# A change to a kernel

A Trainium2 kernel in raw Bass. Each change is traced through the code before it is run; then its result is given, and at the end why.

## The inputs

From the reference program:

~~~python
kernel_name = 'mk_xattn_seq_d2_seqx_r8_7bf2e2'
~~~

The reference program's inputs, by name, type and shape:

~~~text
x: float32 [4, 512, 160]
ctx_768: float32 [4, 77, 96]
L0_xattn_Wq: float32 [160, 160]
L0_xattn_Wk: float32 [96, 160]
L0_xattn_Wv: float32 [96, 160]
L0_xattn_Wq_ca: float32 [4, 160]
L0_xattn_Wk_ca: float32 [96, 160]
L0_xattn_Wv_ca: float32 [96, 160]
L0_xattn_Wout: float32 [160, 160]
L0_xattn_b_out: float32 [160]
L1_xattn_g1: float32 [160]
L1_xattn_be1: float32 [160]
L1_xattn_wq1: float32 [160, 1280]
L1_xattn_wk1: float32 [160, 1280]
L1_xattn_wv1: float32 [160, 1280]
L1_xattn_wo1: float32 [1280, 160]
L1_xattn_bo1: float32 [160]
L1_xattn_g2: float32 [160]
L1_xattn_be2: float32 [160]
L1_xattn_wq2: float32 [160, 1280]
L1_xattn_wk2: float32 [96, 1280]
L1_xattn_wv2: float32 [96, 1280]
L1_xattn_wo2: float32 [1280, 160]
L1_xattn_bo2: float32 [160]
L1_xattn_g3: float32 [160]
L1_xattn_be3: float32 [160]
L1_xattn_w_ff1: float32 [160, 1280]
L1_xattn_b_ff1: float32 [1280]
L1_xattn_w_ff2: float32 [640, 160]
L1_xattn_b_ff2: float32 [160]
~~~

## The kernel

This version passes the check below. Parts that the changes do not touch are left out, as marked.

~~~python
from contextlib import ExitStack
import numpy as np
import concourse.bass as bass
from concourse import mybir
F32 = mybir.dt.float32
F32R = mybir.dt.float32r
ALU = mybir.AluOpType
ACT = mybir.ActivationFunctionType
AX_X = mybir.AxisListType.X
B, S, D = 4, 512, 160
P = 128
QT = S // P
DT = D - P
SK, CTX = 77, 96
# ... lines 15 to 20 left out
INNER = H1 * HD
NPAIR = H1 // 2
DFF = 640
NF = DFF // P
# ... lines 25 to 27 left out
class Signal:
    def __init__(self, ctx, nc, name, per, credit=0, step=1):
        self.sem = ctx.enter_context(nc.semaphore(name))
        self.per, self.credit, self.step = per, credit, step
    def at(self, b, k):
        return (b * self.per + (k + 1) + self.credit) * self.step
def over_batches(eng, body):
    for b in range(B):
        body(b, b < B - 1)
class NormStore:
    def __init__(self, ctx, nc, x):
        self.x = x
        name = "ln_"
        sb = lambda n, s, d=F32: ctx.enter_context(nc.sbuf_tensor(name + n, s, d))
        self.hat = sb("hat", [P, QT, D])
        self.full = sb("full", [P, S])
        self.full_tail = sb("full_tail", [DT, S])
        self.hi, self.lo, self.tail = sb("y_hi", [P, S], F32R), sb("y_lo", [P, S], F32R), sb("y_tail", [3 * DT, S], F32R)
        self.stats = sb("stats", [P, QT, 6])
        self.moments = sb("moments", [P, QT, 2])
        self.veps = sb("veps", [P, QT])
        self.half = sb("half", [P, QT])
        self.eps = sb("eps", [P, QT])
        self.rstd = sb("rstd", [P, QT])
        sig = lambda n, per, credit=0: Signal(ctx, nc, name + n, per, credit)
        self.s_stats = sig("stats_made", QT)
        self.s_noted = ctx.enter_context(nc.semaphore(name + "stats_noted"))
        self.s_moments = sig("moments_made", QT)
        self.s_half = sig("constants_set", 2)
        self.s_veps = sig("veps_made", 1)
        self.s_rstd = sig("rstd_made", 1)
        self.s_hat = sig("hat_made", QT)
        self.s_turned = sig("turned", 2, 2)
        self.s_full = sig("full_made", 2, 2)
        self.s_hi = sig("hi_made", 3, 3)
        self.s_lo = sig("lo_made", 2, 2)
class Norm:
    def __init__(self, store, i, gain, shift):
        self.before, self.gain, self.shift = i * B, gain, shift
        self.x, self.hat, self.full, self.full_tail = store.x, store.hat, store.full, store.full_tail
        self.hi, self.lo, self.tail, self.stats = store.hi, store.lo, store.tail, store.stats
        self.moments, self.veps, self.half, self.eps = store.moments, store.veps, store.half, store.eps
        self.rstd, self.s_stats, self.s_noted, self.s_moments = store.rstd, store.s_stats, store.s_noted, store.s_moments
        self.s_half, self.s_veps, self.s_rstd, self.s_hat = store.s_half, store.s_veps, store.s_rstd, store.s_hat
        self.s_turned, self.s_full, self.s_hi, self.s_lo = store.s_turned, store.s_full, store.s_hi, store.s_lo
        self.second = None
# ... lines 74 to 98 left out
    def standardize(self, dve, b):
        dve.wait_ge(self.s_rstd.sem, self.s_rstd.at(self.before + b, 0))
        dve.wait_ge(self.s_turned.sem, self.s_turned.at(self.before + b, -1))
        for q in range(QT):
            dve.tensor_scalar(self.hat[:, q, :], self.x[:, bass.ds(b * QT + q, 1), :].rearrange("p a d -> p (a d)"),
                              self.moments[:, q, 0:1], self.rstd[:, q:q + 1], ALU.subtract, ALU.mult).then_inc(self.s_hat.sem, 1)
    def turn_main(self, pe, b, ident, bank, bank_free):
        pe.wait_ge(self.s_hat.sem, self.s_hat.at(self.before + b, QT - 1))
        bank_free()
        for q in range(QT):
            last = pe.transpose(bank[:, q * P:(q + 1) * P], self.hat[:, q, 0:P], ident[:])
        last.then_inc(self.s_turned.sem, 1)
    def turn_tail(self, pe, b, ident, bank, bank_free):
        bank_free()
        for q in range(QT):
            last = pe.transpose(bank[0:DT, q * P:(q + 1) * P], self.hat[:, q, P:D], ident[:])
        last.then_inc(self.s_turned.sem, 1)
    def turn(self, pe, b, ident, banks, bank_free):
        self.turn_main(pe, b, ident, banks[0], lambda: bank_free(0))
        self.turn_tail(pe, b, ident, banks[1], lambda: bank_free(1))
    def scale_main(self, act, b, bank):
# ... lines 120 to 122 left out
        act.activation(self.full[:], bank, ACT.Identity, bias=self.shift[:, 0:1], scale=self.gain[:, 0:1]).then_inc(self.s_full.sem, 1)
    def scale_tail(self, act, b, bank):
        act.wait_ge(self.s_turned.sem, self.s_turned.at(self.before + b, 1))
        act.activation(self.full_tail[:], bank[0:DT, :], ACT.Identity, bias=self.shift[0:DT, 1:2], scale=self.gain[0:DT, 1:2]).then_inc(self.s_full.sem, 1)
    def scale(self, act, b, banks):
        self.scale_main(act, b, banks[0])
        self.scale_tail(act, b, banks[1])
# ... lines 130 to 137 left out
    def scale_and_round(self, act, b, banks, operands_free):
        self.scale(act, b, banks)
# ... lines 140 to 162 left out
class Raw:
    def __init__(self, ctx, nc, name):
        self.main = ctx.enter_context(nc.sbuf_tensor(name + "main", [P, INNER], F32))
        self.tail = ctx.enter_context(nc.sbuf_tensor(name + "tail", [3 * DT, INNER], F32))
class Overlaid:
    def __init__(self, main, tail):
        self.main, self.tail = main, tail
class Split:
    LOADS, ROUNDED, REST = 4, 2, 2
    def __init__(self, ctx, nc, name):
        sb = lambda n, s: ctx.enter_context(nc.sbuf_tensor(name + n, s, F32R))
        self.hi, self.lo, self.tail = sb("hi", [P, INNER]), sb("lo", [P, INNER]), sb("tail", [3 * DT, INNER])
    @staticmethod
    def load(sp, w, raw, loaded):
        sp.dma_start(raw.main[:, :], w[0:P, :]).then_inc(loaded, 16)
        for r in range(3):
            sp.dma_start(raw.tail[r * DT:(r + 1) * DT, :], w[P:D, :]).then_inc(loaded, 16)
    def round(self, act, raw, c, rounded):
        act.copy(self.hi[:, c], raw.main[:, c]).then_inc(rounded, 1)
        act.copy(self.tail[:, c], raw.tail[:, c]).then_inc(rounded, 1)
    def rest(self, dve, raw, c, made):
        low = slice(2 * DT, 3 * DT)
        dve.tensor_tensor(self.lo[:, c], raw.main[:, c], self.hi[:, c].bitcast(F32), ALU.subtract).then_inc(made, 1)
        dve.tensor_tensor(self.tail[low, c], raw.tail[low, c], self.tail[low, c].bitcast(F32), ALU.subtract).then_inc(made, 1)
def selfattn(nc, x, ident, ln, next_ln, w_q, w_k, w_v, w_o, bias_o, banks):
    NU = NPAIR * QT
    ND = NU // 2
    LEAD = 2
    V_BUF = (0, 1, 2, 0, 1)
    V_BEFORE = (3 - 5, 4 - 5, 2 - 5, 0, 1)
    RING = 8
    LN_AT = 6
# ... lines 195 to 201 left out
    with ExitStack() as ctx:
        sb = lambda n, s, d=F32: ctx.enter_context(nc.sbuf_tensor("sa_" + n, s, d))
# ... lines 204 to 227 left out
        s_noted = ctx.enter_context(nc.semaphore("sa_inverse_noted"))
# ... lines 229 to 234 left out
        s_bias = sig("bias_added", 1)
        s_x = sig("x_updated", 2, 2)
        def following(b, more):
            return (ln, b + 1, b + 1) if more else (next_ln, b + 1, 0)
        def wait_turned_copied(eng, b, u, e):
            s = s_evac_act if e == 1 else s_evac
            eng.wait_ge(s.sem, s.at(b, u))
        block = ctx.enter_context(nc.Block())
        @block.tensor
        def _(pe):
            for s in (s_q, s_k, s_v, s_scores, s_turn, s_pv, s_o):
                pe.sem_inc(s.sem, s.credit)
            def project_q(b, j, bank=b_proj):
                ln.project(pe, bank, w_q, j * P).then_inc(s_q.sem, 1)
            def project_k(b, j, bank=b_proj):
                ln.project(pe, bank, w_k, j * P).then_inc(s_k.sem, 1)
            def project_v(b, j, bank=b_proj):
                for t in range(2):
                    last = ln.project_tokens(pe, bank[:, t * 2 * P:(t + 1) * 2 * P], w_v, j // 2 * 2 * P, j % 2 * 2 + t, 2 * P)
                last.then_inc(s_v.sem, 1)
            def next_q(b, j):
                if j == 0:
                    ln.ready(pe, b)
# ... lines 258 to 278 left out
            def turns(b, u):
# ... lines 280 to 282 left out
                for e in range(2):
                    if u == 0:
                        pe.wait_ge(s_x.sem, s_x.at(b, e - 2))
                    wait_turned_copied(pe, b, u - 1, e)
                    for q in range(QT):
                        last = pe.transpose(b_turn[e][:, q * P:(q + 1) * P], probs[:, j % 2, e, q, k * P:(k + 1) * P], ident[:])
# ... lines 289 to 301 left out
            def project_out(q, first, end):
                for j in range(first, end):
                    last = pe.matmul(b_turn[q // 2][:, q % 2 * D:(q % 2 + 1) * D], att[:, j, q * P:(q + 1) * P],
                                     w_o[:, j, :], start=(j == 0), stop=(j == NPAIR - 1))
                return last
            ln.ready(pe, 0)
# ... lines 308 to 322 left out
            def batch(b, more):
                for d in range(ND):
                    norm, _, nb = following(b, more)
# ... lines 326 to 330 left out
                    if d == TURN_MAIN:
                        norm.turn_main(pe, nb, ident, b_proj, lambda: pe.wait_ge(s_klo.sem, s_klo.at(b, d // 2 + 2)))
                    if d == TURN_TAIL:
                        norm.turn_tail(pe, nb, ident, b_proj, lambda: pe.wait_ge(s_klo.sem, s_klo.at(b, d // 2 + 2)))
                    turns(b, 2 * d)
                    if d == TURN_MAIN:
                        pe.wait_ge(norm.s_full.sem, norm.s_full.at(norm.before + nb, 0))
                    if d == TURN_TAIL:
                        pe.wait_ge(norm.s_full.sem, norm.s_full.at(norm.before + nb, 1))
# ... lines 340 to 356 left out
        @block.scalar
        def _(act):
            for s in (s_exp, s_att, s_evac_act):
                act.sem_inc(s.sem, s.credit)
            def operands_free(b):
                def wait(eng):
                    eng.wait_ge(s_k.sem, s_k.at(b, -1))
                return wait
            def round_q(b, j, bank=b_proj):
                act.wait_ge(s_q.sem, s_q.at(b, j))
                act.wait_ge(s_scores.sem, s_scores.at(b, QT * (j - 1) - 1))
                act.activation(q_parts[:, j % 2, 0, :], bank, ACT.Copy, scale=SCALE1).then_inc(s_qhi.sem, 1)
# ... lines 369 to 371 left out
            def exps(b, u):
# ... lines 373 to 376 left out
                for e in range(2):
                    act.activation(probs[:, j % 2, e, q, :], b_scores[u % 2][:, e, :], ACT.Exp, bias=negmax[:, u % RING, e:e + 1],
# ... lines 379 to 396 left out
            def batch(b, more):
                for d in range(ND):
                    norm, _, nb = following(b, more)
                    if d == ROUND_AT:
                        norm.round(act, nb, operands_free(b + 1))
                    over(exps, b, 2 * (d + LEAD), NU, more)
                    if d == TURN_MAIN:
                        norm.scale_main(act, nb, b_proj)
                    if d == TURN_TAIL:
                        norm.scale_tail(act, nb, b_proj)
# ... lines 407 to 417 left out
        @block.vector
        def _(dve):
            for s in (s_qlo, s_klo, s_vsb, s_evac, s_x):
                dve.sem_inc(s.sem, s.credit)
            def operands_free(b):
                def wait(eng):
                    eng.wait_ge(s_k.sem, s_k.at(b, -1))
# ... lines 425 to 446 left out
            def update(b):
                for half in range(2):
# ... lines 449 to 452 left out
                    dve.tensor_tensor(xt, b_turn[half][:, 0:2 * D], xt, ALU.add).then_inc(s_x.sem, 1)
# ... lines 454 to 468 left out
            def batch(b, more):
                for d in range(ND):
                    norm, _, nb = following(b, more)
                    m = 2 * (d + LEAD)
                    over(maxima, b, m, NU, more)
                    if d == ROUND_AT:
                        norm.remainder(dve, nb, operands_free(b + 1))
# ... lines 476 to 486 left out
                    if d == LN_AT:
                        norm.statistics(dve, nb)
                    if d == LN_AT + 1:
                        norm.standardize(dve, nb)
                update(b)
            over_batches(dve, batch)
        @block.gpsimd
        def _(pool):
            def scale(b, u):
                j, q = divmod(u, QT)
                pool.wait_ge(s_inv.sem, s_inv.at(b, u))
                pool.sem_inc(s_noted, 1)
                for e in range(2):
                    pool.tensor_scalar(probs[:, j % 2, e, q, :], probs[:, j % 2, e, q, :], inverse[:, u % RING, e:e + 1], 1.0,
                                       ALU.mult, ALU.mult).then_inc(s_norm.sem, 1)
            def add_bias(b):
                pool.wait_ge(ln.s_hat.sem, ln.s_hat.at(ln.before + b, QT - 1))
                xt = x[:, bass.ds(b * QT, QT), :]
                pool.tensor_tensor(xt, xt, bias_o[:].unsqueeze(1).broadcast_to([P, QT, D]), ALU.add).then_inc(s_bias.sem, 1)
            add_bias(0)
            for u in range(2 * LEAD):
                scale(0, u)
            def batch(b, more):
                for d in range(ND):
                    m = 2 * (d + LEAD)
                    over(scale, b, m, NU, more)
                    over(scale, b, m + 1, NU, more)
                    if d == LN_AT:
                        norm, _, nb = following(b, more)
                        norm.deviations(pool, nb)
                    if more and d == LN_AT + 2:
                        add_bias(b + 1)
            over_batches(pool, batch)
def adapter(nc, t, x, ident, ctx_t, banks, splits, later, next_ln):
    w = lambda n: t["L0_xattn_" + n]
    with ExitStack() as ctx:
        sb = lambda n, s, d=F32: ctx.enter_context(nc.sbuf_tensor("ad_" + n, s, d))
        sig = lambda n, per, credit=0, step=1: Signal(ctx, nc, "ad_" + n, per, credit, step)
        N1 = 4
        HC = H0 * HP
# ... lines 527 to 558 left out
        columns = lambda b: bass.ds(b * (INNER // B), INNER // B)
# ... lines 560 to 562 left out
        s_in, s_xrest, s_w, s_wq, s_wo, s_raw, s_later = (ctx.enter_context(nc.semaphore(f"ad_{n}_loaded")) for n in
                                                          ("first_x", "other_x", "weights", "wq", "out_weights", "raw", "later"))
        s_rounded = sig("weights_rounded", Split.ROUNDED * len(splits))
        s_rest = sig("weights_rest", Split.REST * len(splits))
        s_zero = ctx.enter_context(nc.semaphore("ad_cleared"))
        s_zero_diag = ctx.enter_context(nc.semaphore("ad_diagonals_cleared"))
        s_ctx = sig("context_loaded", 2, 0, 16)
        s_noted = ctx.enter_context(nc.semaphore("ad_noted"))
        s_noted_pool = ctx.enter_context(nc.semaphore("ad_noted_pool"))
        s_noted_dve = ctx.enter_context(nc.semaphore("ad_noted_dve"))
# ... lines 573 to 582 left out
        s_kp = sig("k_projected", 1)
# ... lines 584 to 616 left out
        s_x = sig("x_updated", QT, QT)
        N_W, N_WO = 6, H0 + 2
        block = ctx.enter_context(nc.Block())
        @block.sync
        def _(sp):
# ... lines 622 to 626 left out
            sp.dma_start(ident[:], t["ident"]).then_inc(s_in, 16)
# ... lines 628 to 643 left out
            for (weight, parts), raw in zip(splits, raws):
                parts.load(sp, weight, raw, s_raw)
            for tile, src in later:
                sp.dma_start(tile, src).then_inc(s_later, 16)
            with sp.Fori(1, B) as b:
# ... lines 649 to 651 left out
            sp.wait_ge(s_later, 16 * len(later))
        @block.tensor
        def _(pe):
            for s in (s_turn1, s_pv1, s_turn, s_pv, s_add2, s_o):
                pe.sem_inc(s.sem, s.credit)
            next_ln.start_tensor(pe)
            pe.wait_ge(s_in, 32)
            def turn_inputs(b):
                pe.wait_ge(s_ctx.sem, s_ctx.at(b, 1))
                pe.transpose(banks[7][0:CTX, 0:SK], context[:], ident[0:SK, 0:SK]).then_inc(s_cturn.sem, 1)
                pe.wait_ge(s_pad.sem, s_pad.at(b, 0))
                for g in range(G):
                    for q in range(QT):
                        last = pe.transpose(banks[2 + g][:, q * P:(q + 1) * P], x_pad[:, q, g * HG:(g + 1) * HG, :].rearrange("p h c -> p (h c)"), ident[:])
                    last.then_inc(s_xturn.sem, 1)
            def project_context(b):
# ... lines 668 to 675 left out
                last.then_inc(s_kp.sem, 1)
# ... lines 677 to 689 left out
            def batch(b, more):
# ... lines 691 to 700 left out
                def scores(q):
                    if q == 0:
                        pe.wait_ge(s_q.sem, s_q.at(b, G - 1))
                        pe.wait_ge(s_kd.sem, s_kd.at(b, 2 * HG - 1))
                        pe.wait_ge(s_x.sem, s_x.at(b, -1))
# ... lines 706 to 802 left out
        def _(act):
# ... lines 804 to 815 left out
            def copy_queries(b):
                for g in range(G):
                    act.wait_ge(s_qp.sem, s_qp.at(b, g))
                    act.activation(q_t[:, g, :], banks[2 + g], ACT.Copy, scale=SCALE0).then_inc(s_q.sem, 1)
# ... lines 820 to 822 left out
            def batch(b, more):
# ... lines 824 to 847 left out
                for h in range(0, H0, 2):
# ... lines 849 to 851 left out
                    if h == 0:
                        act.wait_ge(s_q2p.sem, s_q2p.at(b, 0))
                        act.activation(flat(q2[:]), banks[7][:, 0:G * CTX], ACT.Copy, scale=SCALE0).then_inc(s_q2.sem, 1)
# ... lines 855 to 857 left out
                act.wait_ge(s_raw, 16 * Split.LOADS * len(splits))
                for (_, parts), raw in zip(splits, raws):
                    parts.round(act, raw, columns(b), s_rounded.sem)
# ... lines 861 to 872 left out
                else:
                    act.wait_ge(s_later, 16 * len(later))
                    next_ln.scale_and_round(act, 0, banks[2:4], lambda eng: None)
            over_batches(act, batch)
        @block.vector
        def _(dve):
            dve.sem_inc(s_x.sem, s_x.credit)
            dve.sem_inc(s_evac[1].sem, s_evac[1].credit)
            next_ln.start_vector(dve)
# ... lines 882 to 895 left out
            def place_context(b):
                dve.wait_ge(s_kp.sem, s_kp.at(b, 0))
# ... lines 898 to 910 left out
            def batch(b, more):
# ... lines 912 to 938 left out
                if not more:
                    next_ln.statistics(dve, 0)
                for p in range(NP):
                    if not more and p == NP // 2:
                        next_ln.standardize(dve, 0)
# ... lines 944 to 971 left out
                for i, ((_, parts), raw) in enumerate(zip(splits, raws)):
                    dve.wait_ge(s_rounded.sem, s_rounded.at(b, Split.ROUNDED * (i + 1) - 1))
                    parts.rest(dve, raw, columns(b), s_rest.sem)
                dve.wait_ge(s_bias.sem, s_bias.at(b, 0))
                for half in range(2):
                    dve.wait_ge(s_o.sem, s_o.at(b, half))
                    for i in range(2):
                        xt = x[:, bass.ds(b * QT + 2 * half + i, 1), :].rearrange("p a d -> p (a d)")
                        dve.tensor_tensor(xt, banks[5 + half][:, i * D:(i + 1) * D], xt, ALU.add).then_inc(s_x.sem, 1)
                if not more:
                    next_ln.remainder(dve, 0, lambda eng: None)
            over_batches(dve, batch)
        @block.gpsimd
        def _(pool):
            next_ln.start_gpsimd(pool)
# ... lines 987 to 991 left out
            def batch(b, more):
                if not more:
                    next_ln.deviations(pool, 0)
# ... lines 995 to 999 left out
                pool.tensor_copy(ctx_t[:, bass.ds(b, 1), :].rearrange("p a k -> p (a k)"), c_t[:]).then_inc(s_ctall.sem, 1)
# ... lines 1001 to 1009 left out
class Folded:
# ... lines 1011 to 1016 left out
    def __init__(self, ctx, nc):
        sb = lambda n, s, d: ctx.enter_context(nc.sbuf_tensor("fold_" + n, s, d))
        self.hi, self.lo = (sb(n, [P, B, self.CHUNKS, self.EVEN], F32R) for n in ("hi", "lo"))
        self.tail = sb("tail", [3 * DT, B, self.CHUNKS, self.EVEN], F32R)
        self.values = sb("values", [self.WIDTH, B, self.TILES, D], F32)
# ... lines 1022 to 1024 left out
        at = lambda h: h // self.CH * self.EVEN + h % self.CH * SK
# ... lines 1026 to 1028 left out
    def pieces(self, h):
        k, end = 0, h * SK
        while k < SK:
            i, p = divmod(h * SK + k, self.WIDTH)
# ... lines 1033 to 1039 stand in the diff
    NT = B * QT
    HH = H1 // 2
    CH = folded.CH
    RING = 3
    GROUPS = [list(range(i, min(i + QT, folded.TILES))) for i in range(0, folded.TILES, QT)]
    NG = len(GROUPS)
    STAT_STEP = 3
    TURN_AT, BIAS_AT, STATS_AT, HAT_AT = 0, 1, 2, 3
    SPLIT_AT = 3
    with ExitStack() as ctx:
        sb = lambda n, s, d=F32: ctx.enter_context(nc.sbuf_tensor("ca_" + n, s, d))
        sig = lambda n, per, credit=0, step=1: Signal(ctx, nc, "ca_" + n, per, credit, step)
        k_t = sb("k_t", [P, BUFS, N])
        v_t = sb("v_t", [P, BUFS, N])
        probs = sb("probs", [P, RING, 2, HH, SK])
        turned = sb("turned", [folded.WIDTH, folded.TILES, P])
        top, total, inverse = (sb(n, [P, RING, 2, HH]) for n in ("top", "total", "inverse"))
        ln.second = (sb("y_hi", [P, S], F32R), sb("y_lo", [P, S], F32R), sb("y_tail", [3 * DT, S], F32R))
        as_stage = lambda flat: flat[0:SK, 0:2 * B * D].rearrange("p (e b d) -> p e b d", e=2, b=B)
        stage = [as_stage(turned[:].rearrange("p i q -> p (i q)")),
                 as_stage(probs[:, RING - 1, :, :, :].rearrange("p a h k -> p (a h k)"))]
        raw = Overlaid(wq_t[:].rearrange("p j d -> p (j d)")[:, 0:INNER], w_k[:])
        b_main, b_tail, b_u, b_k, b_v = banks.pair(0), banks.pair(2), banks.pair(4), banks[6], banks[7]
        b_scores, b_turn, b_out = [banks.pair(0), banks.pair(2)], banks[4:6], banks[6:8]
        s_kp = sig("k_made", NPAIR)
# ... lines 1065 to 1074 left out
        s_placed = [ctx.enter_context(nc.semaphore(f"ca_values_placed{i}")) for i in range(BUFS)]
        s_even = ctx.enter_context(nc.semaphore("ca_last_columns_cleared"))
        moves = [sum(1 for e in range(2) for _ in folded.pieces(2 * j + e)) for j in range(NPAIR)]
# ... lines 1078 to 1085 left out
        s_noted = ctx.enter_context(nc.semaphore("ca_inverse_noted"))
# ... lines 1087 to 1090 left out
        s_x = sig("x_updated", 1, 2)
        s_raw, s_later = (ctx.enter_context(nc.semaphore(f"ca_{n}_loaded")) for n in ("raw", "later"))
        s_rounded = sig("next_rounded", Split.ROUNDED)
        s_rest = sig("next_rest", Split.REST)
        columns = lambda b: slice(b * (INNER // B), (b + 1) * (INNER // B))
        cols = lambda j: slice(j * P, (j + 1) * P)
        half = lambda e: slice(e * HD, (e + 1) * HD)
        all_keys = ctx_t[:].rearrange("p b k -> p (b k)")
        def following(b):
            return (ln, b + 1) if b + 1 < B else (next_ln, 0)
        turns_of = []
        for t in range(NT):
            normed = ["main", "tail"] if t % QT == TURN_AT else []
# ... lines 1104 to 1106 left out
        def wait_turn_bank(pe, t, what):
# ... lines 1108 to 1111 left out
            else:
                t0, before = turns_of[n]
                if before in ("main", "tail"):
                    norm, nb = following(t0 // QT)
                    pe.wait_ge(norm.s_full.sem, norm.s_full.at(norm.before + nb, 0 if before == "main" else 1))
                else:
                    pe.wait_ge(s_evac.sem, s_evac.at(t0, before))
        def operands_free(b):
            def wait(eng):
# ... lines 1121 to 1127 stand in the diff
                sp.wait_ge(s_u0.sem, s_u0.at(0, j))
                sp.wait_ge(s_u1.sem, s_u1.at(0, j))
                for e in range(2):
                    for i, p, k, n in folded.pieces(2 * j + e):
                        sp.dma_start(folded.values[p:p + n, :, i, :], stage[j % BUFS][k:k + n, e, :, :]).then_inc(s_placed[j % BUFS], 16)
            sp.wait_ge(s_scores.sem, s_scores.at(0, 0))
            next_parts.load(sp, next_w, raw, s_raw)
            for tile, src in later:
                sp.dma_start(tile, src).then_inc(s_later, 16)
            sp.wait_ge(s_later, 16 * len(later))
        @block.tensor
        def _(pe):
            for s in (s_main, s_tail, s_u, s_turn, s_pv):
                pe.sem_inc(s.sem, s.credit)
            def keys(j):
                pe.wait_ge(s_k.sem, s_k.at(0, j - 1))
                pe.matmul(b_k[:, 0:N], w_k[:, cols(j)], all_keys, start=True, stop=True).then_inc(s_kp.sem, 1)
            def values(j):
                pe.wait_ge(s_v.sem, s_v.at(0, j - 1))
                pe.matmul(b_v[:, 0:N], w_v[:, cols(j)], all_keys, start=True, stop=True).then_inc(s_vp.sem, 1)
            def main(j):
                pe.wait_ge(s_k.sem, s_k.at(0, j))
                pe.wait_ge(s_lo.sem, s_lo.at(0, 2 * j - 2))
                for e in range(2):
                    last = pe.matmul(b_main[:, e, 0:N], wq_t[half(e), j, 0:P], k_t[half(e), j % BUFS, :], start=True, stop=True)
                last.then_inc(s_main.sem, 1)
            def tail(j):
                pe.wait_ge(s_lo.sem, s_lo.at(0, 2 * j - 1))
                for e in range(2):
                    last = pe.matmul(b_tail[0:3 * DT, e, 0:N], wq_t[half(e), j, P:P + 3 * DT], k_t[half(e), j % BUFS, :], start=True, stop=True)
                last.then_inc(s_tail.sem, 1)
            def outputs(j, part):
# ... lines 1160 to 1164 left out
                for i in range(B // 2):
                    b = part * B // 2 + i
                    for e in range(2):
                        last = pe.matmul(b_u[0:SK, e, i * D:(i + 1) * D], v_t[half(e), j % BUFS, b * SK:(b + 1) * SK], w_o[half(e), j, :],
                                         start=True, stop=True)
                last.then_inc(s_u.sem, 1)
            def scores(t, u):
                b, q = divmod(t, QT)
                if q == 0 and u == 0:
                    ln.ready(pe, b)
# ... lines 1175 to 1178 left out
                y_hi, y_lo, y_tail = ln.operands(b)
                r = slice(q * P, (q + 1) * P)
                for c in range(2):
                    w = lambda tile: tile[:, b, 2 * u + c, :]
                    bank = b_scores[u][:, c, 0:folded.EVEN]
                    pe.matmul(bank, y_hi[:, r], w(folded.hi), start=True, stop=False)
                    pe.matmul(bank, y_lo[:, r], w(folded.hi), start=False, stop=False)
                    pe.matmul(bank, y_hi[:, r], w(folded.lo), start=False, stop=False)
                    last = pe.matmul(bank, y_tail[:, r], w(folded.tail), start=False, stop=True)
                last.then_inc(s_scores.sem, 1)
            def turns(t, g):
# ... lines 1190 to 1193 left out
                for n, i in enumerate(GROUPS[g]):
                    c, w = folded.STARTS[i], folded.rows(i)
                    last = pe.transpose(bank[0:w, n * P:(n + 1) * P], p[:, c:c + w], ident[:])
                last.then_inc(s_turn.sem, 1)
            def products(t, g):
# ... lines 1199 to 1201 left out
                if g == 0:
                    pe.wait_ge(s_x.sem, s_x.at(t - 2, 0))
                pe.wait_ge(s_evac.sem, s_evac.at(t, g))
                for i in GROUPS[g]:
                    w = folded.rows(i)
                    last = pe.matmul(b_out[t % 2][:, 0:D], turned[0:w, i, :], folded.values[0:w, t // QT, i, :],
                                     start=(i == 0), stop=(i == folded.TILES - 1))
                last.then_inc(s_pv.sem, 1)
            keys(0)
            for j in range(NPAIR):
                main(j)
                tail(j)
                if j >= LAG:
                    outputs(j - LAG, 0)
                if j + 1 < NPAIR:
                    keys(j + 1)
# ... lines 1218 to 1230 left out
            for t in range(NT):
                turns(t, 0)
                turns(t, 1)
                if t + 2 < NT:
                    scores(t + 2, 0)
                if t % QT == TURN_AT:
                    norm, nb = following(t // QT)
                    norm.turn_main(pe, nb, ident, turn_bank(t, "main"), lambda: wait_turn_bank(pe, t, "main"))
                    norm.turn_tail(pe, nb, ident, turn_bank(t, "tail"), lambda: wait_turn_bank(pe, t, "tail"))
# ... lines 1240 to 1242 left out
                if t + 2 < NT:
# ... lines 1244 to 1247 left out
        by_head = folded.pair
        by_batch = lambda bank: bank[:, :, 0:N].rearrange("p e (b k) -> p e b k", b=B)
        two = B // 2
        batches = (slice(0, two), slice(two, B))
        def copy_outputs(copy, eng, j, part, done):
            eng.wait_ge(s_u.sem, s_u.at(0, 2 * j + part))
            if j >= BUFS:
                eng.wait_ge(s_placed[j % BUFS], placed(j - BUFS))
            copy(stage[j % BUFS][:, :, batches[part], :].rearrange("p e b d -> p e (b d)"), b_u[0:SK, :, 0:two * D]).then_inc(done.sem, 1)
        @block.scalar
        def _(act):
            for s in (s_k, s_u0):
                act.sem_inc(s.sem, s.credit)
            def copy_keys(j):
                act.wait_ge(s_kp.sem, s_kp.at(0, j))
                act.wait_ge(s_tail.sem, s_tail.at(0, j - 2))
                act.activation(k_t[:, j % BUFS, :], b_k[:, 0:N], ACT.Copy, scale=SCALE1).then_inc(s_k.sem, 1)
# ... lines 1265 to 1268 left out
            def copy_turned(t, g):
# ... lines 1270 to 1274 left out
                w = max(folded.rows(i) for i in GROUPS[g])
# ... lines 1276 to 1278 left out
            for j in range(NPAIR):
                act.wait_ge(s_main.sem, s_main.at(0, j))
                act.copy(by_head(folded.hi[:], j), by_batch(b_main)).then_inc(s_hi.sem, 1)
                act.wait_ge(s_tail.sem, s_tail.at(0, j))
                act.copy(by_head(folded.tail[:], j), by_batch(b_tail[0:3 * DT])).then_inc(s_hi.sem, 1)
# ... lines 1284 to 1294 left out
            for t in range(NT):
                b = t // QT
                if t + 1 < NT:
# ... lines 1298 to 1300 left out
                if t % QT == TURN_AT:
                    norm, nb = following(b)
                    norm.scale_main(act, nb, turn_bank(t, "main"))
                    norm.scale_tail(act, nb, turn_bank(t, "tail"))
                copy_turned(t, 2)
                if t % QT == TURN_AT:
                    norm.round(act, nb, operands_free(b + 1))
                if t + 2 < NT:
                    exps(t + 2, 0)
                copy_turned(t, 3)
                if t % QT == SPLIT_AT:
                    act.wait_ge(s_raw, 16 * Split.LOADS)
                    next_parts.round(act, raw, columns(b), s_rounded.sem)
        @block.vector
        def _(dve):
            for s in (s_v, s_lo, s_sub, s_x):
# ... lines 1317 to 1339 left out
            def update(t):
# ... lines 1341 to 1343 left out
                dve.tensor_tensor(x[:, t, :], b_out[t % 2][:, 0:D], x[:, t, :], ALU.add).then_inc(s_x.sem, 1)
            for j in range(NPAIR):
                dve.wait_ge(s_hi.sem, s_hi.at(0, 2 * j))
                dve.tensor_tensor(by_head(folded.lo[:], j), by_batch(b_main), by_head(folded.hi[:], j).bitcast(F32), ALU.subtract).then_inc(s_lo.sem, 1)
                dve.wait_ge(s_hi.sem, s_hi.at(0, 2 * j + 1))
                dve.tensor_tensor(by_head(folded.tail[low], j), by_batch(b_tail[low]), by_head(folded.tail[low], j).bitcast(F32),
                                  ALU.subtract).then_inc(s_lo.sem, 1)
                if j >= LAG - 1:
                    copy_values(j - LAG + 1)
                if j >= LAG:
                    copy_outputs(dve.tensor_copy, dve, j - LAG, 1, s_u1)
                if j == STAT_STEP:
                    ln.statistics(dve, 1)
            copy_values(NPAIR - 1)
            shift(0, 0)
            shift(0, 1)
            invert(0, 0)
            invert(0, 1)
            shift(1, 0)
            shift(1, 1)
            invert(1, 0)
            for t in range(NT):
                b = t // QT
                if t + 2 < NT:
                    shift(t + 2, 0)
                if t + 1 < NT:
# ... lines 1370 to 1372 left out
                if t + 2 < NT:
                    shift(t + 2, 1)
                    invert(t + 2, 0)
                if t % QT == TURN_AT:
                    norm, nb = following(b)
                    norm.remainder(dve, nb, operands_free(b + 1))
                if t % QT == STATS_AT and b + 1 < B:
                    norm, nb = following(b + 1)
                    norm.statistics(dve, nb)
                if t % QT == SPLIT_AT:
                    dve.wait_ge(s_rounded.sem, s_rounded.at(b, Split.ROUNDED - 1))
                    next_parts.rest(dve, raw, columns(b), s_rest.sem)
            update(NT - 1)
        @block.gpsimd
        def _(pool):
            for tile in (folded.hi, folded.lo, folded.tail):
                pool.memset(tile[:, :, :, folded.EVEN - 1:folded.EVEN].bitcast(F32), 0.0).then_inc(s_even, 1)
            def add_bias(b):
                pool.wait_ge(ln.s_hat.sem, ln.s_hat.at(ln.before + b, QT - 1))
                xt = x[:, b * QT:(b + 1) * QT, :]
                pool.tensor_tensor(xt, xt, bias_o[:].unsqueeze(1).broadcast_to([P, QT, D]), ALU.add).then_inc(s_bias.sem, 1)
            def scale(t, u):
                p = probs[:, t % RING, u, :, :]
                pool.wait_ge(s_inv.sem, s_inv.at(t, u))
                pool.sem_inc(s_noted, 1)
                pool.tensor_tensor(p, p, inverse[:, t % RING, u, :].unsqueeze(2).broadcast_to([P, HH, SK]), ALU.mult).then_inc(s_norm.sem, 1)
            add_bias(0)
            ln.deviations(pool, 1)
            ln.standardize(pool, 1)
            for u in range(2):
                scale(0, u)
            scale(1, 0)
            for t in range(NT):
                b = t // QT
                if t + 1 < NT:
                    scale(t + 1, 1)
                if t % QT == HAT_AT and b + 1 < B:
                    norm, nb = following(b + 1)
                    norm.deviations(pool, nb)
                    norm.standardize(pool, nb)
                if t + 2 < NT:
# ... lines 1414 to 1420 stand in the diff
        gate = sb("gate", [P, 2, S])
        h = sb("h", [P, NF, S])
        b_gate, b_a, b_out, b_ln = banks[0:2], banks[2:4], banks[4:6], banks[6:8]
        s_g = sig("gate_projected", NF)
        s_a = sig("a_projected", NF, 1)
        s_gelu = sig("gelu_made", NF, 1)
        s_h = sig("h_made", NF, 2)
        s_o = sig("out_projected", 2, 1)
        s_bias = sig("bias_added", 1)
# ... lines 1430 to 1436 stand in the diff
                pe.sem_inc(s.sem, s.credit)
            def turn_norm(b):
                ln.turn(pe, b, ident, b_ln, lambda i: pe.wait_ge(ln.s_full.sem, ln.s_full.at(ln.before + b, i - 2)))
            def batch(b, more):
                ln.ready(pe, b)
                for m in range(NF):
                    before = max(m - 2, -1)
                    pe.wait_ge(s_gelu.sem, s_gelu.at(b, before))
                    ln.project(pe, b_gate[m % 2], w_1, DFF + m * P).then_inc(s_g.sem, 1)
                    pe.wait_ge(s_h.sem, s_h.at(b, before))
                    ln.project(pe, b_a[m % 2], w_1, m * P).then_inc(s_a.sem, 1)
                    if more and m == NF - 3:
                        turn_norm(b + 1)
                for half in range(2):
                    pe.wait_ge(s_x.sem, s_x.at(b, 2 * half + 1 - QT))
                    for t in range(2):
                        q = 2 * half + t
                        for m in range(NF):
                            if q == 0:
                                pe.wait_ge(s_h.sem, s_h.at(b, m))
                            last = pe.matmul(b_out[half][:, t * D:(t + 1) * D], h[:, m, q * P:(q + 1) * P],
                                             w_2[:, m, :], start=(m == 0), stop=(m == NF - 1))
                    last.then_inc(s_o.sem, 1)
            over_batches(pe, batch)
        @block.scalar
        def _(act):
            act.sem_inc(s_gelu.sem, 1)
            def operands_free(b):
                return lambda eng: eng.wait_ge(s_a.sem, s_a.at(b, -1))
            def batch(b, more):
                for m in range(NF):
                    act.wait_ge(s_g.sem, s_g.at(b, m))
                    act.wait_ge(s_h.sem, s_h.at(b, max(m - 2, -1)))
                    act.activation(gate[:, m % 2, :], b_gate[m % 2], ACT.Gelu_apprx_tanh, bias=b_1[:, NF + m:NF + m + 1]).then_inc(s_gelu.sem, 1)
                    if more and m == NF - 3:
                        ln.scale(act, b + 1, b_ln)
                if more:
                    ln.round(act, b + 1, operands_free(b + 1))
            over_batches(act, batch)
        @block.vector
        def _(dve):
            for s in (s_h, s_x):
                dve.sem_inc(s.sem, s.credit)
            def operands_free(b):
                return lambda eng: eng.wait_ge(s_a.sem, s_a.at(b, -1))
            def batch(b, more):
                if more:
                    ln.statistics(dve, b + 1)
                for m in range(NF):
# ... lines 1486 to 1488 left out
                    dve.scalar_tensor_tensor(out=h[:, m, :], in0=b_a[m % 2], scalar=b_1[:, m:m + 1], in1=gate[:, m % 2, :],
                                             op0=ALU.add, op1=ALU.mult).then_inc(s_h.sem, 1)
                    if more and m == 0:
                        ln.standardize(dve, b + 1)
                if more:
                    ln.remainder(dve, b + 1, operands_free(b + 1))
                dve.wait_ge(s_bias.sem, s_bias.at(b, 0))
                for half in range(2):
                    dve.wait_ge(s_o.sem, s_o.at(b, half))
                    for t in range(2):
                        xt = x[:, bass.ds(b * QT + 2 * half + t, 1), :].rearrange("p a d -> p (a d)")
                        dve.tensor_tensor(xt, b_out[half][:, t * D:(t + 1) * D], xt, ALU.add).then_inc(s_x.sem, 1)
            over_batches(dve, batch)
        @block.gpsimd
        def _(pool):
            def batch(b, more):
                if more:
                    ln.deviations(pool, b + 1)
                pool.wait_ge(ln.s_hat.sem, ln.s_hat.at(ln.before + b, QT - 1))
                xt = x[:, bass.ds(b * QT, QT), :]
                pool.tensor_tensor(xt, xt, bias_o.unsqueeze(1).broadcast_to([P, QT, D]), ALU.add).then_inc(s_bias.sem, 1)
            over_batches(pool, batch)
        @block.sync
        def _(sp):
            tiles = out.rearrange("b (q p) d -> p (b q) d", p=P)
            with sp.Fori(0, B) as b:
                sp.wait_ge(s_x.sem, s_x.at(b, QT - 1))
                sp.sem_inc(s_noted, 1)
                sp.dma_start(tiles[:, bass.ds(b * QT, QT), :], x[:, bass.ds(b * QT, QT), :]).then_inc(s_out.sem, 16)
            sp.wait_ge(s_out.sem, s_out.at(B - 1, 0))
class Banks:
    def __init__(self, psum):
        self.psum = psum
    def __getitem__(self, i):
        if isinstance(i, slice):
            return [self.psum[:, k, :] for k in range(*i.indices(8))]
        return self.psum[:, i, :]
    def pair(self, i):
        return self.psum[:, i:i + 2, :]
def build(nc, t, out):
    w = lambda n: t["L1_xattn_" + n]
    with ExitStack() as ctx:
        psum = ctx.enter_context(nc.psum_tensor("banks", [P, 8, 512], F32))
        banks = Banks(psum)
        keep = lambda n, s, d=F32: ctx.enter_context(nc.sbuf_tensor(n, s, d))
        x = keep("x", [P, B * QT, D])
        ident = keep("ident", [P, P])
        ctx_t = keep("ctx_t", [CTX, B, SK])
        bias = {n: keep(n, [P, D]) for n in ("bo1", "bo2")}
        gains = {n: keep(n, [P, 2]) for n in ("g1", "be1", "g2", "be2", "g3", "be3")}
        b_1 = keep("b_1", [P, 2 * NF])
        wb = Split(ctx, nc, "wb_")
        store = NormStore(ctx, nc, x)
        ln1, ln2, ln3 = (Norm(store, i, gains[f"g{i + 1}"], gains[f"be{i + 1}"]) for i in range(3))
        pairs = lambda ap: ap.rearrange("(j p) d -> p j d", p=P)
        beside = lambda n, s: ctx.enter_context(nc.sbuf_tensor(n, s, F32, side="right"))
        w_o2, w_k2, w_v2 = beside("w_o2", [P, NPAIR, D]), beside("w_k2", [CTX, INNER]), beside("w_v2", [CTX, INNER])
        wq_t = beside("w_q2_t", [P, NPAIR, P + 3 * DT])
        w_2, b_2 = w_o2[:, 0:NF, :], w_o2[:, NF, :]
        with ExitStack() as early:
            wa, wc = (Split(early, nc, f"w{c}_") for c in "ac")
            w_o1 = early.enter_context(nc.sbuf_tensor("w_o1", [P, NPAIR, D], F32))
            later = [(b_1[:, m:m + 1], w("b_ff1")[m * P:(m + 1) * P].unsqueeze(1)) for m in range(2 * NF)]
            later += [(to[:], w(name).unsqueeze(0).broadcast_to([P, D])) for name, to in bias.items()]
            for name, to in gains.items():
                later += [(to[:, 0:1], w(name)[0:P].unsqueeze(1)), (to[0:DT, 1:2], w(name)[P:D].unsqueeze(1))]
            later += [(w_o1[:], pairs(w("wo1"))), (w_o2[:], pairs(w("wo2"))), (w_k2[:], w("wk2")), (w_v2[:], w("wv2"))]
# ... lines 1556 to 1566 stand in the diff
    nc = bacc.Bacc("TRN2", target_bir_lowering=False, num_devices=1)
    arrays = {"in_" + n: np.ascontiguousarray(a) for n, a in inputs.items()}
    wq2 = arrays.pop("in_L1_xattn_wq2")
    arrays["in_L1_xattn_wq2_t"] = np.ascontiguousarray(np.concatenate([wq2.T] + [wq2[P:D].T] * 2, axis=1))
# ... lines 1571 to 1575 left out
    out = nc.dram_tensor("out", (B, S, D), F32, kind="ExternalOutput").ap()
# ... lines 1577 to 1579 left out
~~~

## The check

Each version is built for the chip and then run in the instruction-level simulator with its race detector on. The run must end, and the outputs must be finite and agree with the reference within bounds. A version can fail by a data race, a semaphore race, a deadlock, NaN or inf, wrong values, a read of memory that it has not written, or a refusal by the build. The simulator fills memory that was never written with NaN and refuses most reads of bytes that still belong to an earlier tile.

## Change 1, to the kernel above

~~~diff
--- before.py
+++ after.py
@@ -1033,7 +1033,7 @@
             n = min(SK - k, self.WIDTH - p)
             yield i, p, k, n
             k += n
-def crossattn(nc, x, ident, ctx_t, ln, next_ln, wq_t, w_k, w_v, w_o, folded, bias_o, banks, next_w, next_parts, later):
+def crossattn(nc, block, x, ident, ctx_t, ln, next_ln, wq_t, w_k, w_v, w_o, folded, bias_o, banks, next_w, next_parts, later):
     N = B * SK
     BUFS = 2
     LAG = 2
@@ -1121,7 +1121,6 @@
                 if b >= 2:
                     eng.wait_ge(s_scores.sem, s_scores.at(QT * (b - 2) + QT - 1, 1))
             return wait
-        block = ctx.enter_context(nc.Block())
         @block.sync
         def _(sp):
             for j in range(NPAIR):
@@ -1414,7 +1413,7 @@
                     scale(t + 2, 0)
                 if t % QT == BIAS_AT and b + 1 < B:
                     add_bias(b + 1)
-def feedfwd(nc, x, ident, ln, w_1, b_1, w_2, bias_o, banks, out):
+def feedfwd(nc, block, x, ident, ln, w_1, b_1, w_2, bias_o, banks, out):
     with ExitStack() as ctx:
         sb = lambda n, s, d=F32: ctx.enter_context(nc.sbuf_tensor("ff_" + n, s, d))
         sig = lambda n, per, credit=0, step=1: Signal(ctx, nc, "ff_" + n, per, credit, step)
@@ -1430,7 +1429,6 @@
         s_x = sig("x_updated", QT, QT)
         s_out = sig("out_stored", 1, 0, 16)
         s_noted = ctx.enter_context(nc.semaphore("ff_x_noted"))
-        block = ctx.enter_context(nc.Block())
         @block.tensor
         def _(pe):
             for s in (s_a, s_o):
@@ -1556,11 +1554,12 @@
             later += [(wq_t[:], pairs(w("wq2_t")))]
             adapter(nc, t, x, ident, ctx_t, banks, [(w("wq1"), wa), (w("wk1"), wb), (w("wv1"), wc)], later, ln1)
             selfattn(nc, x, ident, ln1, ln2, wa, wb, wc, w_o1, bias["bo1"], banks)
+        block = ctx.enter_context(nc.Block())
         with ExitStack() as folding:
             folded = Folded(folding, nc)
-            crossattn(nc, x, ident, ctx_t, ln2, ln3, wq_t, w_k2, w_v2, w_o2, folded, bias["bo2"], banks, w("w_ff1"), wb,
+            crossattn(nc, block, x, ident, ctx_t, ln2, ln3, wq_t, w_k2, w_v2, w_o2, folded, bias["bo2"], banks, w("w_ff1"), wb,
                       [(w_2, pairs(w("w_ff2"))), (b_2, w("b_ff2").unsqueeze(0).broadcast_to([P, D]))])
-        feedfwd(nc, x, ident, ln3, wb, b_1, w_2, b_2, banks, out)
+        feedfwd(nc, block, x, ident, ln3, wb, b_1, w_2, b_2, banks, out)
 def kernel(**inputs):
     import concourse.bacc as bacc
     from concourse.bass_utils import run_bass_kernel_spmd
~~~

### Trace

1. The hunks in order.
   - `crossattn` takes a parameter `block`.
   - Its own `nc.Block()` line goes.
   - `feedfwd` takes `block`, and its own `nc.Block()` line goes.
   - `build` opens one Block before `Folded` and passes it to both stages, so it closes with the outer `ExitStack`.
   - No tile, bank, shape or index is edited. The boundary between the two stages, and any joining of engines there, is removed. The `ca_` and `fold_` allocations now end while the Block is still open.

2. PSUM first: can the first `feedfwd` matmuls meet late readers? `b_gate` is banks 0 and 1, and `b_a` is banks 2 and 3. In `crossattn` these are `b_scores`, read by DVE's `shift`. PE reaches `feedfwd` after turning and multiplying t=15, whose data come through that `shift`. `b_out` is banks 4 and 5, formerly `b_turn`. `products` waits `s_evac.at(t, g)` for each group before its matmuls, so at t=15 both banks are evacuated. Closed on this chain, parts of which are among left-out lines.

3. Banks 6 and 7 become `b_ln`, and DVE `update(15)` reads bank 7. `turn_norm(1)` runs at m=NF-3=2 and first waits `s_hat.at(before + 1, 3)`. Those increments come from `ln.standardize(dve, b + 1)`, which sits on DVE after `update(NT - 1)`. The Trainium skill states that the VectorE queue is strict FIFO. The bank is therefore released through `s_hat`.

4. SBUF: `gate` takes 2*512*4 = 4096 bytes per partition and `h` takes 5*512*4 = 10240, in space that `folded` or the `ca_` tiles freed. If they land on `folded.hi`, its last readers are the PE matmuls of `scores(15, ...)`, issued at t=13. ACT writes `gate` after `s_g`, raised by a later PE matmul; the skill says matmuls complete in program order. DVE writes `h` after `s_a`, also from PE. No fault is shown here, though exact addresses are not printed.

5. `x` and the norm. Batch 0 of ln3 is standardized on GpSimd at t=11 (b=2, `following(3)` gives `(next_ln, 0)`), turned at t=12 and scaled there. In `feedfwd`, GpSimd runs `ln.deviations(pool, 1)` and then the bias addition on `x[:, 0:4]`. The internal waits of `deviations` are among left-out lines; it consumes DVE's statistics, which follow `update(15)`.

6. Next, who writes the operand of that bias addition? `bias_o` in `feedfwd` is `b_2`, which is `w_o2[:, NF, :]`. Its writer is the `later` list passed to `crossattn`: `(b_2, w("b_ff2")...)`. SP issues `sp.dma_start(tile, src).then_inc(s_later, 16)`, two DMAs, and `sp.wait_ge(s_later, 32)`. That wait holds SP alone. Formerly SP's section had to finish before the Block ended and `feedfwd` began.

7. Does GpSimd inherit that wait now? Its `feedfwd` section waits on `ln.s_hat` (value reached at t=11) and whatever `deviations` contains; both concern ACT, DVE, PE or GpSimd work. SP in `feedfwd` only waits `s_x` and stores; it signals nobody before that. No printed consumer waits `s_later`. ACT's `act.wait_ge(s_raw, 16 * Split.LOADS)` covers the four raw loads only, and the skill says DMAs on one queue are not ordered in completion. The DMA write of `b_2` and the GpSimd read have no edge between them.

8. The same for `w_2`: `pe.matmul(... w_2[:, m, :] ...)` waits `s_h`, `s_x`, never `s_later`. The DMA may well land early, since it is issued after `s_scores.at(0, 0)`, so values could be right; the missing order remains.

9. The weights `wb`: `next_parts.round` for columns(3) runs at t=15 on ACT, and `rest` on DVE after `s_rounded`. `ln.ready(pe, 0)` concerns norm tiles rounded at t=12. Gate m=0 reads columns 640 to 767, and PE waits neither `s_rounded` nor `s_rest` in print. Later m are partly covered through `s_gelu` and `s_h`, whose increments follow those instructions. The DVE credit `sem_inc(s_h)` is standalone, and the skill warns that a sequencer increment does not show earlier engine work complete.

10. Semaphores: the `ca_` ones are released before the `ff_` ones are taken, inside one open Block. Whether numbers repeat and how they are cleared is not printed, so a semaphore race is possible but unproved.

11. Weighing: PSUM and the overlay tiles hold by real chains. The DMA into `b_2` and `w_2` loses its only route to GpSimd and PE, on every schedule. The forecast is a data race, with reused semaphores second.

Verdict before the run: it fails with a data race (chance of passing: 12 in 100).

### Result

The version failed with a data race.

~~~text
RaceCondition: Single-core race (core 0)
READ(wb_lo) without proper synchronization with prior op WRITE(wb_lo) which is DVE instruction #1132, but this READ is only synchronized with DVE instructions through #1130.
Prior Instruction I-12337 : DVE TensorTensor wait:S[ca_next_rounded]>=8 out=[dt.float32r@wb_lo_set+960:[[1280, 128], [1, 320]]] in=[dt.float32@w_q2_t_set+960:[[2240, 128], [1, 320]], dt.float32@wb_hi_set+960:[[1280, 128], [1, 320]]] op=AluOpType.subtract  update:S[ca_next_rest]++1
Current Instruction I-12519 :  PE Matmult out=[dt.float32@banks_set:[[4096, 128], [1, 512]]] in=[dt.float32r@ln_y_hi_set:[[512, 128], [1, 512]], dt.float32r@wb_lo_set+896:[[1280, 128], [1, 128]]] start_tensor_calc=False stop_tensor_calc=False tile_size=(128, 128) tile_position=(0, 0) 
~~~

## Why change 1 failed

Another version passed the same check. Against the failing version (the hunks that bear on the fault; 10 others are left out):

~~~diff
--- before.py
+++ after.py
@@ -1397,23 +1403,25 @@
                 pool.tensor_tensor(p, p, inverse[:, t % RING, u, :].unsqueeze(2).broadcast_to([P, HH, SK]), ALU.mult).then_inc(s_norm.sem, 1)
             add_bias(0)
             ln.deviations(pool, 1)
-            ln.standardize(pool, 1)
             for u in range(2):
                 scale(0, u)
             scale(1, 0)
             for t in range(NT):
                 b = t // QT
-                if t + 1 < NT:
-                    scale(t + 1, 1)
                 if t % QT == HAT_AT and b + 1 < B:
                     norm, nb = following(b + 1)
                     norm.deviations(pool, nb)
-                    norm.standardize(pool, nb)
+                if t + 1 < NT:
+                    scale(t + 1, 1)
                 if t + 2 < NT:
                     scale(t + 2, 0)
-                if t % QT == BIAS_AT and b + 1 < B:
+                if t % QT == SPLIT_AT and b + 1 < B:
                     add_bias(b + 1)
-def feedfwd(nc, block, x, ident, ln, w_1, b_1, w_2, bias_o, banks, out):
+        return Handover(parts=lambda eng: (eng.wait_ge(s_rounded.sem, s_rounded.at(B - 1, Split.ROUNDED - 1)),
+                                           eng.wait_ge(s_rest.sem, s_rest.at(B - 1, Split.REST - 1))),
+                        loaded=lambda eng: eng.wait_ge(s_later, 16 * len(later)),
+                        updated=lambda eng: eng.wait_ge(s_x.sem, s_x.at(NT - 1, 0)))
+def feedfwd(nc, block, cross, x, ident, ln, w_1, b_1, w_2, bias_o, banks, out):
     with ExitStack() as ctx:
         sb = lambda n, s, d=F32: ctx.enter_context(nc.sbuf_tensor("ff_" + n, s, d))
         sig = lambda n, per, credit=0, step=1: Signal(ctx, nc, "ff_" + n, per, credit, step)
@@ -1455,6 +1467,7 @@
                             last = pe.matmul(b_out[half][:, t * D:(t + 1) * D], h[:, m, q * P:(q + 1) * P],
                                              w_2[:, m, :], start=(m == 0), stop=(m == NF - 1))
                     last.then_inc(s_o.sem, 1)
+            cross.parts(pe)
             over_batches(pe, batch)
         @block.scalar
         def _(act):
@@ -1514,6 +1528,9 @@
                 sp.sem_inc(s_noted, 1)
                 sp.dma_start(tiles[:, bass.ds(b * QT, QT), :], x[:, bass.ds(b * QT, QT), :]).then_inc(s_out.sem, 16)
             sp.wait_ge(s_out.sem, s_out.at(B - 1, 0))
+class Handover:
+    def __init__(self, parts, loaded, updated):
+        self.parts, self.loaded, self.updated = parts, loaded, updated
 class Banks:
     def __init__(self, psum):
         self.psum = psum
@@ -1553,13 +1570,13 @@
             later += [(w_o1[:], pairs(w("wo1"))), (w_o2[:], pairs(w("wo2"))), (w_k2[:], w("wk2")), (w_v2[:], w("wv2"))]
             later += [(wq_t[:], pairs(w("wq2_t")))]
             adapter(nc, t, x, ident, ctx_t, banks, [(w("wq1"), wa), (w("wk1"), wb), (w("wv1"), wc)], later, ln1)
-            selfattn(nc, x, ident, ln1, ln2, wa, wb, wc, w_o1, bias["bo1"], banks)
-        block = ctx.enter_context(nc.Block())
+            block = ctx.enter_context(nc.Block())
+            x_ready = selfattn(nc, block, x, ident, ln1, ln2, wa, wb, wc, w_o1, bias["bo1"], banks)
         with ExitStack() as folding:
             folded = Folded(folding, nc)
-            crossattn(nc, block, x, ident, ctx_t, ln2, ln3, wq_t, w_k2, w_v2, w_o2, folded, bias["bo2"], banks, w("w_ff1"), wb,
+            cross = crossattn(nc, block, x, x_ready, ident, ctx_t, ln2, ln3, wq_t, w_k2, w_v2, w_o2, folded, bias["bo2"], banks, w("w_ff1"), wb,
                       [(w_2, pairs(w("w_ff2"))), (b_2, w("b_ff2").unsqueeze(0).broadcast_to([P, D]))])
-        feedfwd(nc, block, x, ident, ln3, wb, b_1, w_2, b_2, banks, out)
+        feedfwd(nc, block, cross, x, ident, ln3, wb, b_1, w_2, b_2, banks, out)
 def kernel(**inputs):
     import concourse.bacc as bacc
     from concourse.bass_utils import run_bass_kernel_spmd
~~~

The shared Block removes the stage boundary that stood between `crossattn` and `feedfwd`; the separate `nc.Block()` of each stage protected the weights in the passing kernel (its exit code is not printed, so the join there is inferred).

At b=3, t=15, `next_parts.rest(dve, raw, columns(b), s_rest.sem)` writes `wb_lo` columns 960 to 1279, after `s_rounded` reaches 3*2+2 = 8. That is the reported write. `ln.project(pe, b_gate[m % 2], w_1, DFF + m * P)` at m=2 reads 640+256 = 896 to 1023, so 960 to 1023 overlap. Gate m=0 and m=1 stop at 895.

Before gate m=2, apart from `ln.ready(pe, 0)`, PE waits only `s_gelu.at(0, 0)` and, earlier, `s_gelu.at(0, -1)` = 1 and `s_h.at(0, -1)` = 2, met by the standalone ACT and DVE credits. The gelu follows the ACT rounding, so `hi` is covered. Nothing waits `s_rest`, and PE is ordered only through DVE #1130, not #1132.

The repair returns `Handover(parts=...)` and calls `cross.parts(pe)` before `over_batches(pe, batch)`, waiting `s_rounded` and `s_rest` at 8. Those increments sit on the writing instructions, so this is a cure.

The PSUM page says a sequencer increment does not show completion, so the order is missing on a chip too; whether the subtract would in fact be late is not run and unclear.

The trace in hindsight. The outcome was reached through another pair. Step 7 decided it with the `b_2` load; the message names `wb_lo`, which step 9 had noted through `s_rest` but step 11 left out of its ranking. Step 9 chose gate m=0, columns 640 to 767, beside columns(3), which start at 960; the first overlap is m=2. 

The missing `s_later` wait stands in the printed code, but this message does not show it (not run). The passing version's `Handover` defines that wait as `loaded`; the lines that would call it are not among the printed hunks. The result does not settle the semaphore reuse of step 10. Steps 4, 5 and 10 rested partly on left-out lines or unprinted addresses.

To carry over. When two stages come to share one Block, list each buffer the earlier stage fills for the later one, intersect the column ranges of the last write and each first read, and require a wait or a barrier that covers that write, such as a wait on the writer's own increment.
